# Reassignment of PSUM banks, output units and aided units, with the waits, feature step and pool order that go with them

A Trainium2 kernel in raw Bass, reviewed for correctness before it was run.

## The reference

~~~python
import numpy as np
import jax
import jax.numpy as jnp
def _softmax(x, axis=-1):
    return jax.nn.softmax(x, axis=axis)
def _gelu(x):
    return jax.nn.gelu(x, approximate=True)
def _silu(x):
    return jax.nn.silu(x)
def _sigmoid(x):
    return jax.nn.sigmoid(x)
def _layernorm(x, axis=-1, eps=1e-05):
    m = jnp.mean(x, axis=axis, keepdims=True)
    v = jnp.var(x, axis=axis, keepdims=True)
    return (x - m) / jnp.sqrt(v + eps)
def _scatter_add(tgt, idx, src, axis=0):
    return tgt.at[idx].add(src)
def _segment_sum(src, seg, n):
    return jax.ops.segment_sum(src, seg, n)
kernel_name = 'mk_conv_preact_d1_conv_nchw512_r2_c320a2'
def setup_inputs(seed: int=0):
    np.random.seed(seed)
    _w = jnp.asarray
    def _rec_inputs():
        import jax
        import jax.numpy as jnp
        _gk = jax.random.key(seed)
        x = -9.26e-05 + 0.9999 * jax.random.normal(jax.random.fold_in(_gk, 1), (32, 256, 48, 48), jnp.float32)
        return x
    x = _rec_inputs()
    def _L0_conv_setup():
        import jax, jax.numpy as jnp
        import numpy as np
        K = 3
        M = 4
        key = jax.random.key(seed)
        ks = jax.random.split(key, 10)
        N, C, H, W = (32, 256, 48, 48)
        Cm = C // M
        P = 256
        sc = 0.05
        x = jax.random.normal(ks[0], (N, C, H, W), jnp.float32)
        Wc = jax.random.normal(ks[1], (Cm, C), jnp.float32) * sc
        bc = jax.random.normal(ks[2], (Cm,), jnp.float32) * sc
        Wkk = jax.random.normal(ks[3], (K * K,), jnp.float32) * sc
        bkk = jax.random.normal(ks[4], (K * K,), jnp.float32) * sc
        Wck = jax.random.normal(ks[5], (Cm, 2), jnp.float32) * sc
        bck = jax.random.normal(ks[6], (Cm,), jnp.float32) * sc
        b_ad = jax.random.normal(ks[7], (Cm,), jnp.float32) * sc
        Wf = jax.random.normal(ks[8], (P, Cm), jnp.float32) * sc
        bf = jax.random.normal(ks[9], (P,), jnp.float32) * sc
        return {'x': x, 'Wc': Wc, 'bc': bc, 'Wkk': Wkk, 'bkk': bkk, 'Wck': Wck, 'bck': bck, 'b_ad': b_ad, 'Wf': Wf, 'bf': bf}
    _L0_conv_all = _L0_conv_setup()
    _L0_conv_in = {k: v for k, v in _L0_conv_all.items() if k in ('Wc', 'bc', 'Wkk', 'bkk', 'Wck', 'bck', 'b_ad', 'Wf', 'bf')}
    del _L0_conv_all
    return {'x': x, 'L0_conv_Wc': _L0_conv_in['Wc'], 'L0_conv_bc': _L0_conv_in['bc'], 'L0_conv_Wkk': _L0_conv_in['Wkk'], 'L0_conv_bkk': _L0_conv_in['bkk'], 'L0_conv_Wck': _L0_conv_in['Wck'], 'L0_conv_bck': _L0_conv_in['bck'], 'L0_conv_b_ad': _L0_conv_in['b_ad'], 'L0_conv_Wf': _L0_conv_in['Wf'], 'L0_conv_bf': _L0_conv_in['bf']}
def reference(x, L0_conv_Wc, L0_conv_bc, L0_conv_Wkk, L0_conv_bkk, L0_conv_Wck, L0_conv_bck, L0_conv_b_ad, L0_conv_Wf, L0_conv_bf):
    import jax
    import jax.numpy as jnp
    def _L0_conv_ref(x, Wc, bc, Wkk, bkk, Wck, bck, b_ad, Wf, bf):
        import jax, jax.numpy as jnp
        import numpy as np
        K = 3
        M = 4
        N, C, H, W = x.shape
        Cm = Wc.shape[0]
        k = K
        pad = (k - 1) // 2
        f = jax.nn.relu(jnp.einsum('oc,nchw->nohw', Wc, x) + bc[None, :, None, None])
        gk1 = jax.nn.relu(jnp.mean(x, axis=(2, 3)) @ Wc.T + bc)
        g_kern = (gk1[:, :, None] * Wkk[None, None, :] + bkk[None, None, :]).reshape(N, Cm, k, k)
        xm = x.reshape(N, C, k, H // k, k, W // k).max(axis=(3, 5))
        sk = jax.nn.relu(jnp.einsum('oc,nckl->nokl', Wc, xm) + bc[None, :, None, None])
        gs = jnp.stack([g_kern, sk], axis=2)
        dynW = jax.nn.relu(jnp.einsum('oj,ncjkl->nockl', Wck, gs) + bck[None, :, None, None, None])
        def conv_one(fn, wn):
            return jax.lax.conv_general_dilated(fn[None], wn, window_strides=(1, 1), padding=[(pad, pad), (pad, pad)])[0]
        y = jax.vmap(conv_one)(f, dynW) + b_ad[None, :, None, None]
        out = jnp.einsum('oc,nchw->nohw', Wf, y) + bf[None, :, None, None]
        return out
    def _gn(v, G=32, eps=1e-05):
        B_, C_, H_, W_ = v.shape
        g = v.reshape(B_, G, C_ // G, H_, W_)
        m = jnp.mean(g, axis=(2, 3, 4), keepdims=True)
        s = jnp.var(g, axis=(2, 3, 4), keepdims=True)
        return ((g - m) / jnp.sqrt(s + eps)).reshape(v.shape)
    def _ln_c(v, eps=1e-06):
        m = jnp.mean(v, axis=1, keepdims=True)
        s = jnp.var(v, axis=1, keepdims=True)
        return (v - m) / jnp.sqrt(s + eps)
    def _ln_t(v, eps=1e-05):
        m = jnp.mean(v, axis=-1, keepdims=True)
        s = jnp.var(v, axis=-1, keepdims=True)
        return (v - m) / jnp.sqrt(s + eps)
    def _to_tokens(v):
        B_, C_, H_, W_ = v.shape
        return v.reshape(B_, C_, H_ * W_).transpose(0, 2, 1)
    def _from_tokens(t, like):
        B_, C_, H_, W_ = like.shape
        return t.transpose(0, 2, 1).reshape(B_, C_, H_, W_)
    x = x + _L0_conv_ref(_gn(x), L0_conv_Wc, L0_conv_bc, L0_conv_Wkk, L0_conv_bkk, L0_conv_Wck, L0_conv_bck, L0_conv_b_ad, L0_conv_Wf, L0_conv_bf)
    return x
_drawn_inputs = setup_inputs
def setup_inputs(seed=0):
    import zlib
    import numpy as np
    out = dict(_drawn_inputs(seed))
    spreads = {}
    factors = {'L0_conv_bc': 4.168,
     'L0_conv_Wkk': 64.0,
     'L0_conv_bkk': 8.0,
     'L0_conv_b_ad': 8.0,
     'L0_conv_bf': 4.329}
    for name, (base, spread) in spreads.items():
        noise = np.random.default_rng([zlib.crc32(name.encode()), seed]).standard_normal(out[name].shape)
        drawn = base * np.exp(spread * noise) if base else spread * noise
        out[name] = jnp.asarray(drawn.astype(out[name].dtype))
    for name, factor in factors.items():
        out[name] = (out[name] * factor).astype(out[name].dtype)
    return out
~~~

## The kernel before

This version passed the check below.

Parts that the change does not touch are left out, as marked.

~~~python
from contextlib import ExitStack
import numpy as np
import concourse.bass as bass
import concourse.mybir as mybir
from concourse.alu_op_type import AluOpType as ALU
ACT = mybir.ActivationFunctionType
F32 = mybir.dt.float32
F16 = mybir.dt.float16
BF16 = mybir.dt.bfloat16
I32 = mybir.dt.int32
AX = mybir.AxisListType
P = 128
HALVES = 2
SIDE = 48
PIX = SIDE * SIDE
C = P * HALVES
CM = 64
K = 3
TAPS = K * K
TERMS = 3
BLOCK = SIDE // K
GROUP = 8
EPS = 1e-5
HROWS = SIDE // 2
HPIX = HROWS * SIDE
CHUNKS = 3
CROWS = HROWS // CHUNKS
CPIX = CROWS * SIDE
MAIN_ROWS = 10
MAIN = MAIN_ROWS * SIDE
REST_ROWS = HROWS - 2 * MAIN_ROWS
REST = REST_ROWS * SIDE
STACK_ROWS = 2 * (REST_ROWS + 1)
LEFT = 2
PITCH = LEFT + SIDE + 2
RING = 7
AHEAD = 5
MEAN, NEG = TAPS, TAPS + 1
FEATS = TAPS + 2
SQ = FEATS
STATS = FEATS + 1
ROOM = 16
HPAD = HPIX + ROOM
XN_BOUND = 136.0
F16_SAFE = 30000.0
EXPONENT_BITS = 0x7F800000
BANK = 512
CONV_BANKS = (0, 1)
F_BANK = 2
STATS_BANK = 7
KK_AT = 16
SHARED_AT = 32
SHARED = 4
OUT_UNITS = ((0, 0, 5), (0, 1, 2), (0, 2, 5), (1, 0, 2), (1, 2, 5), (1, 1, SHARED))
AIDED = (0, 3)
DIRECT = (1, 2, 4, 5)
LAST_UNITS = ((0, 2, 2), (1, 2, 5), (0, 0, 2), (0, 1, 5), (1, 0, 0), (1, 1, SHARED))
LAST_AIDED = 2
EARLY = 2
UNAIDED = 1
PIECES = ((0, MAIN, 0), (MAIN, MAIN, HPAD + REST), (2 * MAIN, REST, 2 * MAIN))
def count(images, add, per=1):
    return images * per + add
def wait(eng, sem, images, add=0, per=1):
    if count(images, add, per) > 0:
        eng.wait_ge(sem, count(images, add, per))
CONST_COLS = {
    "wc_t": HALVES * CM,
    "wf_t": HALVES * P,
    "bc": 1,
    "b_ad": 1,
    "bf": HALVES,
# ... lines 73 to 79 left out
def build(nc, x, consts, out):
    N = x.shape[0]
    assert N > RING
    ctx = ExitStack()
    with ctx:
        def sb(name, shape, dt=F32):
            return ctx.enter_context(nc.sbuf_tensor(name, shape, dt))
        def sem(name):
            return ctx.enter_context(nc.semaphore(name))
# ... lines 89 to 103 left out
        X = sb("X", [P, RING * HALVES * 2 * HPAD + 2 * BLOCK * SIDE])
# ... lines 105 to 122 left out
        Y = sb("Y", [P, 2, HPIX])
        ps = ctx.enter_context(nc.psum_tensor("ps", [P, 8, BANK], F32))
# ... lines 125 to 163 left out
        DYN_STEPS, NORM_STEPS, UNITS = 4, 3, len(OUT_UNITS)
        def inside(i):
            return 0 <= i < N
        def half(u, t):
            return (u * HALVES + t) * 2 * HPAD
        def pixels(u, t):
            at = half(u, t)
            return X[:, at:at + 2 * HPAD].rearrange("p (s f) -> p s f", s=2)[:, :, 0:HPIX]
        def wait_loaded(eng, u, lap, t):
            eng.wait_ge(loaded[u][t], (lap + 1) * 16)
        def squares_known(n):
            return 2 * n + 2 if n <= EARLY else n + EARLY + 3
        def means_known(n):
            return 2 * n + 1 if n <= EARLY + 1 else squares_known(n - 1)
        def aided(n, k):
            return n >= UNAIDED and k in AIDED
        def results(n, k):
            if n < UNAIDED:
                return UNITS * n + k + 1
            before = UNITS * UNAIDED + len(DIRECT) * (n - UNAIDED)
            return before + (DIRECT.index(k) + 1 if n < N - 1 else k + 1 - (k > LAST_AIDED))
        def evacuations(n, k):
            return len(AIDED) * (n - UNAIDED) + (AIDED.index(k) + 1 if n < N - 1 else 1)
        def wait_left(eng, n, k):
            if aided(n, k):
                eng.wait_ge(evacuated, evacuations(n, k))
            else:
                eng.wait_ge(result, results(n, k))
        def wait_last_left(eng, k):
            if k == LAST_AIDED:
                eng.wait_ge(evacuated, evacuations(N - 1, k))
            else:
                eng.wait_ge(result, results(N - 1, k))
        def unit_out(u, t, piece):
            _, width, at = PIECES[piece]
            at += half(u, t)
            pitch = width if piece < 2 else width + ROOM
            return X[:, at:at + 2 * pitch].rearrange("p (b f) -> p b f", b=2)[:, :, 0:width]
        def unit_banks(bank):
            if bank == SHARED:
                return (SHARED, STATS_BANK), SHARED_AT
            return (bank, bank + 1), 0
        def unit_psum(piece, bank):
            (a, b), at = unit_banks(bank)
            return ps[:, a:b + 1:b - a, at:at + PIECES[piece][1]]
        def rest_bank(n):
            return 5 if n == 0 else 4 if n == N - 1 else 3
        def unit_lone(t):
            return lone[:, t, :].rearrange("p (b f) -> p b f", b=2)
        block = ctx.enter_context(nc.Block())
        @block.sync
        def _(sp):
            def load(n, t):
                u, lap = n % RING, n // RING
                wait(sp, stored[u][t], lap, per=16)
                sp.dma_start(pixels(u, t), xd[n, :, t, :].rearrange("p (s f) -> p s f", s=2)) \
                    .then_inc(loaded[u][t], 16)
            def store(n, t):
                sp.wait_ge(result, results(n, 2 if t == 0 else 5))
                if aided(n, 3 * t):
                    sp.wait_ge(added, evacuations(n, 3 * t))
                sp.dma_start(od[n, :, t, :].rearrange("p (s f) -> p s f", s=2), pixels(n % RING, t)) \
                    .then_inc(stored[n % RING][t], 16)
            def store_last(k):
                t, piece, _ = LAST_UNITS[k]
                _, width, _ = PIECES[piece]
                at = (0, PIX - 2 * MAIN, 2 * MAIN)[piece]
                if k == LAST_AIDED:
                    sp.wait_ge(added, evacuations(N - 1, k))
                else:
                    wait_last_left(sp, k)
                sp.dma_start(od[N - 1, :, t, at:at + 2 * width].rearrange("p (b f) -> p b f", b=2),
                             unit_out((N - 1) % RING, t, piece)).then_inc(stored[(N - 1) % RING][t], 16)
            def stack_rows(f, part, n):
                u, lap = n % RING, n // RING
                if inside(n):
                    if part == 0:
                        sp.wait_ge(f_evac, count(n, 1, 2))
                    else:
                        sp.wait_ge(flo_ready, count(n, 1))
                    lanes = slice(CM * part, CM * (part + 1))
                    some = REST_ROWS + 1
                    sp.dma_start(stack[lanes, n % 2, 0:some, :], f[0:CM, n % 2, HROWS + 1 - some:HROWS + 1, :]) \
                        .then_inc(stacked[u], 16)
                    sp.dma_start(stack[lanes, n % 2, some:STACK_ROWS, :], f[CM:P, n % 2, 1:1 + some, :]) \
                        .then_inc(stacked[u], 16)
            load(0, 0)
            load(0, 1)
            sp.dma_start(const[:], consts).then_inc(const_in, 16)
            for n in range(1, AHEAD):
                load(n, 0)
# ... lines 255 to 268 left out
            for b in range(RING):
                for t in range(HALVES):
                    pieces = len(LAST_UNITS) // HALVES if b == (N - 1) % RING else 1
                    sp.wait_ge(stored[b][t], 16 * (len(range(b, N, RING)) + pieces - 1))
        @block.gpsimd
        def _(pool):
# ... lines 275 to 278 left out
            pool.wait_ge(weights_ready, 1)
            def add_to_x(n, k, t, piece, bank):
                out = unit_out(n % RING, t, piece)
                pool.wait_ge(evacuated, evacuations(n, k))
                nc.gpsimd.tensor_tensor(out, out, unit_lone(t), ALU.add).then_inc(added, 1)
            def add_x(k, n):
                if inside(n) and n < N - 1 and aided(n, k):
                    add_to_x(n, k, *OUT_UNITS[k])
            def add_x_last():
                add_to_x(N - 1, LAST_AIDED, *LAST_UNITS[LAST_AIDED])
            def weight_sums(n):
                u, lap = n % RING, n // RING
                if not inside(n):
                    return
                pool.wait_ge(gains_ready, count(n, 1))
                wait(pool, dyn_lo_ready, n)
                w0 = ck[:, 0:1, :].to_broadcast([P, TAPS, CM])
                w1 = ck[:, 1:2, :].to_broadcast([P, TAPS, CM])
                b0 = ck[:, 2:3, :].to_broadcast([P, TAPS, CM])
                g = pool_g[:, n % 2, :].unsqueeze(2).to_broadcast([P, TAPS, CM])
                s = mean_act[:, n % 2, 0:TAPS].unsqueeze(2).to_broadcast([P, TAPS, CM])
                nc.gpsimd.tensor_tensor(dyn_a[:], w0, g, ALU.mult).then_inc(dyn_step, 1)
                nc.gpsimd.tensor_tensor(dyn_b[:], w1, s, ALU.mult).then_inc(dyn_step, 1)
                pool.wait_ge(dyn_step, count(n, 2, DYN_STEPS))
                nc.gpsimd.tensor_tensor(dyn_a[:], dyn_a[:], dyn_b[:], ALU.add).then_inc(dyn_step, 1)
                pool.wait_ge(dyn_step, count(n, 3, DYN_STEPS))
                nc.gpsimd.tensor_tensor(dyn_a[:], dyn_a[:], b0, ALU.add).then_inc(dyn_step, 1)
            def f_low(n):
                u, lap = n % RING, n // RING
                if inside(n):
                    pool.wait_ge(f_evac, count(n, 2, 2))
                    inner = (slice(None), n % 2, slice(1, 1 + HROWS), slice(LEFT, LEFT + SIDE))
                    nc.gpsimd.tensor_tensor(f_lo[inner], f32[:], f_hi[inner], ALU.subtract) \
                        .then_inc(flo_ready, 1)
            weight_sums(0)
            f_low(0)
            weight_sums(1)
            f_low(1)
            for i in range(1, N):
                add_x(0, i - 1)
                weight_sums(i + 1)
                f_low(i + 1)
                add_x(3, i - 1)
            add_x_last()
        @block.scalar
        def _(act):
            act.wait_ge(pads_zero, 1)
            nc.scalar.activation(spare[:, 1:2], spare[:, 0:1], ACT.Sqrt)
            def leave(n, k, t, piece, bank):
                wait(act, added, evacuations(n, k) - 2)
                act.wait_ge(out_mm, count(n, k + 1, UNITS))
                nc.scalar.activation(unit_lone(t), unit_psum(piece, bank), ACT.Identity,
                                     bias=out_bias[:, t:t + 1]).then_inc(evacuated, 1)
            def unit(k, n):
                if inside(n) and n < N - 1 and aided(n, k):
                    leave(n, k, *OUT_UNITS[k])
            def unit_last():
                leave(N - 1, LAST_AIDED, *LAST_UNITS[LAST_AIDED])
            def y_main_last():
                act.wait_ge(main_mm, N)
                nc.scalar.activation(Y[:, (N - 1) % 2, MAIN:2 * MAIN], ps[:, CONV_BANKS[1], 0:MAIN],
                                     ACT.Identity).then_inc(y_last, 1)
            def square_sum(t, n):
                u, lap = n % RING, n // RING
                if inside(n):
                    act.wait_ge(neg_ready, count(n, 1))
                    wait(act, squares, n, t - 1, HALVES)
                    nc.scalar.activation(unused[:, t], pixels(u, t), ACT.Square,
                                         scale=1.0 / SIDE, bias=neg_mean[:, n % 2, 1:2],
                                         accum_out=feats[:, (n + 1) % 2, t, SQ:SQ + 1]).then_inc(squares, 1)
            def channel_mean(t, n):
                u, lap = n % RING, n // RING
                if inside(n):
                    wait_loaded(act, u, lap, t)
                    wait(act, squares, n, t - 1, HALVES)
                    if n == 0:
                        act.wait_ge(pads_zero, 2)
                    wait(act, feats_read, n, -1)
                    nc.scalar.activation(unused[:, t], pixels(u, t), ACT.Identity, scale=1.0 / PIX,
                                         accum_out=feats[:, n % 2, t, MEAN:MEAN + 1]).then_inc(means, 1)
            def deviation(n):
                u, lap = n % RING, n // RING
                if inside(n):
                    act.wait_ge(var_ready, count(n, 1))
                    nc.scalar.activation(norm[:, n % 2, 1:2], norm[:, n % 2, 0:1], ACT.Sqrt) \
                        .then_inc(std_ready, 1)
            def f_out(n):
# ... lines 366 to 368 left out
                act.wait_ge(relu_ready, count(n, 1))
                wait(act, rest_mm, n, -1)
                if n == 0:
                    act.wait_ge(pads_zero, 4)
# ... lines 373 to 376 left out
                nc.scalar.activation(rows.rearrange("p (b r) w -> p b r w", b=CHUNKS), src, ACT.Relu,
                                     bias=bias).then_inc(f_evac, 1)
                wait(act, flo_ready, n)
                nc.scalar.activation(f32[:].rearrange("p (b r) w -> p b r w", b=CHUNKS), src, ACT.Relu,
                                     bias=bias).then_inc(f_evac, 1)
            def weights_high(n):
                u, lap = n % RING, n // RING
                if inside(n):
                    act.wait_ge(dyn_step, count(n, DYN_STEPS, DYN_STEPS))
                    wait(act, rest_mm, n, -1)
                    nc.scalar.activation(dyn_hi[:, n % 2], dyn_a[:], ACT.Relu).then_inc(dyn_hi_ready, 1)
            channel_mean(0, 0)
# ... lines 389 to 396 left out
            square_sum(0, 1)
            square_sum(1, 1)
            deviation(1)
            channel_mean(0, 2)
            channel_mean(1, 2)
            f_out(1)
            weights_high(1)
            for i in range(1, EARLY):
                square_sum(0, i + 1)
                square_sum(1, i + 1)
                unit(0, i - 1)
                deviation(i + 1)
                channel_mean(0, i + 2)
                channel_mean(1, i + 2)
                f_out(i + 1)
                unit(3, i - 1)
                weights_high(i + 1)
            square_sum(0, EARLY + 1)
            square_sum(1, EARLY + 1)
            channel_mean(0, EARLY + 2)
            channel_mean(1, EARLY + 2)
            for i in range(EARLY, N):
                unit(0, i - 1)
                deviation(i + 1)
                square_sum(0, i + 2)
                square_sum(1, i + 2)
                f_out(i + 1)
                unit(3, i - 1)
                weights_high(i + 1)
                channel_mean(0, i + 3)
                channel_mean(1, i + 3)
            y_main_last()
            unit_last()
        @block.vector
        def _(dve):
            done = [0]
            def link(ins):
                done[0] += 1
                ins.then_inc(setup_dve, 1)
                dve.wait_ge(setup_dve, done[0])
            def pow2_below(col):
                c = bnd[:, col:col + 1].bitcast(I32)
                link(nc.vector.tensor_scalar(c, c, EXPONENT_BITS, None, ALU.bitwise_and))
            def magnitudes():
                dve.wait_ge(const_in, 16)
                link(nc.vector.scalar_tensor_tensor(out=wc_abs[:], in0=wct[:], scalar=-1.0, in1=wct[:],
                                                    op0=ALU.mult, op1=ALU.max))
                link(nc.vector.scalar_tensor_tensor(out=bc_abs[:], in0=bcr[:], scalar=-1.0, in1=bcr[:],
                                                    op0=ALU.mult, op1=ALU.max))
                link(nc.vector.tensor_reduce(bnd[:, 6:8], kk[:], AX.X, ALU.max, apply_absolute_value=True))
                link(nc.vector.tensor_reduce(bnd[:, 8:11], ck[:], AX.X, ALU.max, apply_absolute_value=True))
            def f_bounds():
                dve.wait_ge(bound_mm, 1)
                link(nc.vector.scalar_tensor_tensor(out=f_bound[:], in0=ps[:, 0, 0:CM], scalar=XN_BOUND, in1=bc_abs[:],
                                                    op0=ALU.mult, op1=ALU.add))
                link(nc.vector.tensor_reduce(bnd[:, 2:3], f_bound[:], AX.X, ALU.max))
                link(nc.vector.tensor_scalar(bnd[:, 3:4], bnd[:, 2:3], 1e-20, 1.0 / F16_SAFE, ALU.max, ALU.mult))
                link(nc.vector.reciprocal(bnd[:, 4:5], bnd[:, 3:4]))
                pow2_below(4)
                link(nc.vector.reciprocal(bnd[:, 5:6], bnd[:, 4:5]))
                link(nc.vector.tensor_scalar(wct[:], wct[:], bnd[:, 4:5], None, ALU.mult))
                link(nc.vector.tensor_scalar(bcs[:], bcs[:], bnd[:, 4:5], None, ALU.mult))
            def weight_bounds():
# ... lines 460 to 469 left out
            def scaled_weights():
# ... lines 471 to 476 left out
                nc.vector.tensor_copy(pst[:, KK_AT:KK_AT + TAPS], kk[:, 1, :]).then_inc(weights_ready, 1)
            def leave(n, k, t, piece, bank):
                dve.wait_ge(out_mm, count(n, k + 1, UNITS))
                out = unit_out(n % RING, t, piece)
                nc.vector.scalar_tensor_tensor(out=out, in0=unit_psum(piece, bank), scalar=out_bias[:, t:t + 1],
                                               in1=out, op0=ALU.add, op1=ALU.add).then_inc(result, 1)
            def unit(k, n):
                if inside(n) and n < N - 1 and not aided(n, k):
                    leave(n, k, *OUT_UNITS[k])
            def unit_last(k):
                leave(N - 1, k, *LAST_UNITS[k])
            def gains(n):
                u, lap = n % RING, n // RING
                if inside(n):
                    dve.wait_ge(f_mm, count(n, 1, CHUNKS))
                    wait(dve, f_evac, n, -2, 2)
                    wait(dve, dyn_step, n, 2 - 2 * DYN_STEPS, DYN_STEPS)
                    proj = ps[:, F_BANK + CHUNKS - 1, CPIX:CPIX + FEATS]
                    nc.vector.tensor_scalar(f_bias[:, n % 2:n % 2 + 1], proj[:, NEG:NEG + 1], bcs[:], None,
# ... lines 496 to 499 left out
                    nc.vector.scalar_tensor_tensor(out=pool_g[:, n % 2, :], in0=kk[:, 0, :],
                                                   scalar=mean_act[:, n % 2, MEAN:MEAN + 1],
                                                   in1=pst[:, KK_AT:KK_AT + TAPS], op0=ALU.mult, op1=ALU.add) \
                        .then_inc(gains_ready, 1)
            def begin_maxima(t, n):
                if n == 0:
# ... lines 506 to 518 left out
            def middle_maxima(t, n):
                u = n % RING
                if inside(n):
# ... lines 522 to 524 left out
                    nc.vector.tensor_reduce(
                        feats[:, n % 2, t, K:2 * K],
                        X[:, at:at + 2 * pitch].rearrange("p (k f) -> p k f", k=2)[:, :, 0:rows]
                        .rearrange("p k (h l w) -> p l k h w", h=BLOCK // 2, l=K),
                        AX.XYZ, ALU.max).then_inc(maxima, 1)
# ... lines 530 to 532 left out
            def y_main_out(n):
                u, lap = n % RING, n // RING
                if inside(n):
                    dve.wait_ge(main_mm, count(n, 1))
                    banks = 2 if n < N - 1 else 1
                    nc.vector.tensor_copy(Y[:, n % 2, 0:banks * MAIN].rearrange("p (b f) -> p b f", b=banks),
                                          ps[:, 0:banks, 0:MAIN]).then_inc(y_main, 1)
            def y_rest_out(n):
                u, lap = n % RING, n // RING
                if inside(n):
                    dve.wait_ge(rest_mm, count(n, 1))
                    nc.vector.tensor_copy(Y[:, n % 2, 2 * MAIN:HPIX], ps[:, rest_bank(n), 0:REST]) \
                        .then_inc(y_rest, 1)
            def variance(n):
                u, lap = n % RING, n // RING
                if inside(n):
                    dve.wait_ge(stats_mm, squares_known(n))
                    nc.vector.tensor_scalar(norm[:, n % 2, 0:1], pst[:, 1:2], pst[:, 3:4], EPS,
                                            ALU.add, ALU.add).then_inc(var_ready, 1)
            def normalise(n):
                u, lap = n % RING, n // RING
                if inside(n):
                    dve.wait_ge(std_ready, count(n, 1))
                    var, std, r0, e, half = (norm[:, n % 2, q:q + 1] for q in range(5))
                    nc.vector.reciprocal(r0, std).then_inc(norm_step, 1)
                    dve.wait_ge(norm_step, count(n, 1, NORM_STEPS))
                    nc.vector.scalar_tensor_tensor(out=e, in0=r0, scalar=var, in1=r0,
                                                   op0=ALU.mult, op1=ALU.mult).then_inc(norm_step, 1)
                    dve.wait_ge(norm_step, count(n, 2, NORM_STEPS))
                    nc.vector.tensor_scalar(half, e, -0.5, 1.5, ALU.mult, ALU.add).then_inc(norm_step, 1)
                    dve.wait_ge(norm_step, count(n, 3, NORM_STEPS))
                    wait(dve, f_mm, n, -CHUNKS, CHUNKS)
                    nc.vector.tensor_scalar(wcn_t[:, n % 2], wct[:], r0, half, ALU.mult, ALU.mult) \
                        .then_inc(wcn_ready, 1)
            def negate_mean(n):
                u, lap = n % RING, n // RING
                if inside(n):
                    dve.wait_ge(stats_mm, means_known(n))
                    wait(dve, squares, n, -HALVES, HALVES)
                    nc.vector.scalar_tensor_tensor(out=neg_mean[:, n % 2], in0=pst[:, 0:1].to_broadcast([P, 2]),
                                                   scalar=pst[:, 2:3], in1=neg_scale[:],
                                                   op0=ALU.add, op1=ALU.mult).then_inc(neg_ready, 1)
            def features(n):
                u, lap = n % RING, n // RING
                if inside(n):
                    dve.wait_ge(neg_ready, count(n, 1))
                    dve.wait_ge(maxima, count(n, 2 * HALVES, 2 * HALVES))
                    at = half(u, 0)
                    room = X[:, at:at + HALVES * 2 * HPAD].rearrange("p (t s f) -> p t s f", t=HALVES, s=2)
                    nc.vector.tensor_scalar(
                        room[:, :, :, HPIX:HPIX + FEATS],
                        feats[:, n % 2, :, 0:FEATS].unsqueeze(2).to_broadcast([P, HALVES, 2, FEATS]),
                        neg_mean[:, n % 2, 0:1], None, ALU.add).then_inc(feats_read, 1)
            def weights_low(n):
                u, lap = n % RING, n // RING
                if inside(n):
                    dve.wait_ge(dyn_hi_ready, count(n, 1))
                    nc.vector.scalar_tensor_tensor(out=dyn_lo[:, n % 2].rearrange("p k o -> p (k o)"),
# ... lines 591 to 597 left out
            f_bounds()
            features(0)
            weight_bounds()
            variance(0)
            normalise(0)
            scaled_weights()
            gains(0)
            maximum(0, 1)
            negate_mean(1)
            maximum(1, 1)
            features(1)
            weights_low(0)
            maximum(0, 2)
            variance(1)
            normalise(1)
            y_main_out(0)
            gains(1)
            maximum(1, 2)
            negate_mean(2)
            features(2)
            y_rest_out(0)
            weights_low(1)
            for i in range(1, N - 1):
                middle_maxima(0, i + 2)
                middle_maxima(1, i + 2)
                variance(i + 1)
                if i >= EARLY:
                    negate_mean(i + 2)
                normalise(i + 1)
                unit(0, i - 1)
                unit(1, i - 1)
                gains(i + 1)
                outer_maxima(0, i + 2)
                if i < EARLY:
                    negate_mean(i + 2)
                outer_maxima(1, i + 2)
                features(i + 2)
                unit(2, i - 1)
                unit(3, i - 1)
                y_main_out(i)
                unit(4, i - 1)
                unit(5, i - 1)
                weights_low(i + 1)
                y_rest_out(i)
            unit(1, N - 2)
            y_rest_out(N - 1)
            unit(2, N - 2)
            unit(4, N - 2)
            unit(5, N - 2)
            unit_last(0)
            unit_last(1)
            y_main_out(N - 1)
            for k in (3, 4, 5):
                unit_last(k)
        @block.tensor
        def _(pe):
            def setup():
                pe.wait_ge(const_in, 16)
                for t in range(HALVES):
                    mm = nc.tensor.matmul(ps[:, 0, CM + t:CM + t + 1], wft[0:CM, t, :], bads[0:CM, :],
                                          start=True, stop=True)
                mm.then_inc(bias_mm, 1)
                group_means(0)
                pe.wait_ge(setup_dve, 1)
                for t in range(HALVES):
                    mm = nc.tensor.matmul(ps[:, 0, 0:CM], ones[:], wc_abs[:, t, :],
                                          start=(t == 0), stop=(t == HALVES - 1))
                mm.then_inc(bound_mm, 1)
            def conv_main(term, n):
                u, lap = n % RING, n // RING
                if not inside(n):
                    return
                if term == 0:
                    pe.wait_ge(f_evac, count(n, 1, 2))
                    pe.wait_ge(dyn_hi_ready, count(n, 1))
                    wait(pe, y_main, n)
                    if n == 0:
                        pe.wait_ge(weights_ready, 1)
                else:
                    pe.wait_ge(dyn_lo_ready if term == 1 else flo_ready, count(n, 1))
                w, f = ((dyn_hi, f_hi), (dyn_lo, f_hi), (dyn_hi, f_lo))[term]
                for tap in range(TAPS):
                    dy, dx = divmod(tap, K)
                    for q, h in ((0, 0), (1, 1), (0, 1), (1, 0)):
                        lanes = slice(CM * q, CM * (q + 1))
                        r = REST_ROWS * q + MAIN_ROWS * h + dy
                        mm = nc.tensor.matmul(
                            ps[CM * h:CM * (h + 1), CONV_BANKS[q], 0:MAIN],
                            w[lanes, n % 2, tap, :],
                            f[lanes, n % 2, r:r + MAIN_ROWS, LEFT - 1 + dx:LEFT - 1 + dx + SIDE],
                            start=(term == 0 and tap == 0), stop=(term == TERMS - 1 and tap == TAPS - 1))
                if term == TERMS - 1:
                    mm.then_inc(main_mm, 1)
            def conv_rest(n):
                u, lap = n % RING, n // RING
                if not inside(n):
                    return
                pe.wait_ge(dyn_lo_ready, count(n, 1))
                if n > 0:
                    pe.wait_ge(f_evac, count(min(n + 1, N - 1), 2, 2))
                if 0 < n < N - 1:
                    wait_left(pe, n - 1, 3)
                pe.wait_ge(stacked[u], (lap + 1) * 64)
                for w, lanes in ((dyn_hi, slice(0, P)), (dyn_lo, slice(0, CM))):
                    for tap in range(TAPS):
                        dy, dx = divmod(tap, K)
                        for h in range(2):
                            r = REST_ROWS * h + dy
                            mm = nc.tensor.matmul(
                                ps[CM * h:CM * (h + 1), rest_bank(n), 0:REST],
                                w[lanes, n % 2, tap, :],
                                stack[lanes, n % 2, r:r + REST_ROWS, LEFT - 1 + dx:LEFT - 1 + dx + SIDE],
                                start=(w is dyn_hi and tap == 0), stop=(w is dyn_lo and tap == TAPS - 1))
                mm.then_inc(rest_mm, 1)
            def project_f(n):
                u, lap = n % RING, n // RING
                if not inside(n):
                    return
                pe.wait_ge(wcn_ready, count(n, 1))
                pe.wait_ge(feats_read, count(n, 1))
                wait(pe, f_evac, n, 0, 2)
                wait(pe, relu_ready, n)
                if inside(n - 3):
                    wait_left(pe, n - 3, 5)
                for c in reversed(range(CHUNKS)):
                    width = CPIX + FEATS if c == CHUNKS - 1 else CPIX
                    if c == 1 and inside(n - 2):
                        wait_left(pe, n - 2, 1)
                    for t in range(HALVES):
                        for h in range(2):
                            at = half(u, t) + HPAD * h + CPIX * c
                            mm = nc.tensor.matmul(ps[CM * h:CM * (h + 1), F_BANK + c, 0:width],
                                                  wcn_t[:, n % 2, t, :], X[:, at:at + width],
                                                  start=(t == 0), stop=(t == HALVES - 1))
                    mm.then_inc(f_mm, 1)
            def product(n, k, t, piece, bank):
                at, width, _ = PIECES[piece]
                banks, col = unit_banks(bank)
                for q in range(2):
                    lanes = slice(CM * q, CM * (q + 1))
                    mm = nc.tensor.matmul(ps[:, banks[q], col:col + width], wft[lanes, t, :],
                                          Y[lanes, n % 2, at:at + width],
                                          start=True, stop=True)
                mm.then_inc(out_mm, 1)
            def unit(k, n):
                if not inside(n) or n == N - 1:
                    return
                f_left = count(min(n + 2, N - 1), 2, 2)
                if k == 0:
                    pe.wait_ge(y_main, count(n, 1))
                    if n == 0:
                        pe.wait_ge(y_rest, 1)
                    else:
                        wait_left(pe, n - 1, 5)
                if k == 1:
                    pe.wait_ge(y_rest, count(n, 1))
                    pe.wait_ge(f_evac, count(n + 1, 2, 2))
                    if n > 0:
                        wait_left(pe, n - 1, 3)
                if k == 2:
                    pe.wait_ge(y_rest, count(n, 1))
                    wait_left(pe, n, 0)
                if k == 3:
                    pe.wait_ge(f_evac, f_left)
                    wait_left(pe, n, 1)
                if k == 4:
                    wait_left(pe, n, 2)
                if k == 5:
                    pe.wait_ge(f_evac, f_left)
                    if n == N - 2:
                        pe.wait_ge(y_rest, N)
                    if n > 0:
                        wait_left(pe, n - 1, 5)
                product(n, k, *OUT_UNITS[k])
            def unit_last(k):
                if k == 0:
                    pe.wait_ge(y_rest, N)
                    wait_left(pe, N - 2, 3)
                if k == 1:
                    wait_left(pe, N - 2, 5)
                if k == 2:
                    pe.wait_ge(y_main, N)
                    wait_last_left(pe, 0)
                if k == 3:
                    pe.wait_ge(y_last, 1)
                    wait_last_left(pe, 1)
                if k == 5:
                    wait_left(pe, N - 2, 5)
                product(N - 1, k, *LAST_UNITS[k])
            def group_means(n):
                pe.wait_ge(means, count(n, HALVES, HALVES))
                wait(pe, gains_ready, n)
                wait(pe, neg_ready, n)
                wait(pe, var_ready, n)
                nc.tensor.matmul(pst[:, 0:3:2], gsum[:], feats[:, n % 2, :, MEAN],
                                 start=True, stop=True).then_inc(stats_mm, 1)
            def group_squares(n):
                pe.wait_ge(squares, count(n, HALVES, HALVES))
                wait(pe, var_ready, n)
                nc.tensor.matmul(pst[:, 1:4:2], gsum[:], feats[:, (n + 1) % 2, :, SQ],
                                 start=True, stop=True).then_inc(stats_mm, 1)
            def group_sums(n):
                if inside(n):
                    pe.wait_ge(squares, count(n, HALVES, HALVES))
                    pe.wait_ge(means, count(min(n + 1, N - 1), HALVES, HALVES))
                    pe.wait_ge(var_ready, count(n - 1, 1))
                    pe.wait_ge(neg_ready, count(n, 1))
                    nc.tensor.matmul(pst[:, 0:4], gsum[:], feats[:, (n + 1) % 2, :, MEAN:SQ + 1:SQ - MEAN],
                                     start=True, stop=True).then_inc(stats_mm, 1)
            setup()
# ... lines 808 to 849 left out
def kernel(x, L0_conv_Wc, L0_conv_bc, L0_conv_Wkk, L0_conv_bkk, L0_conv_Wck, L0_conv_bck,
# ... lines 851 to 878 left out
    args = [nc.dram_tensor(k, a.shape, mybir.dt.from_np(a.dtype), kind="ExternalInput").ap()
            for k, a in arrays.items()]
    out = nc.dram_tensor("out", (n, C, PIX), F32, kind="ExternalOutput").ap()
# ... lines 882 to 885 left out
~~~

## The change

The change moves the statistics to bank 5, so that every output unit uses two adjacent banks, and after image 0 gives banks 6 and 7 wholly to output units. The short shared unit becomes unit 3 in banks 4 and 5, and unit 4 becomes the second unit that ScalarE evacuates. After image 0 the remainder convolution always uses bank 4. Waits are redrawn to match, `features` runs one iteration later, and Pool does the next image's weights before its additions to x.

~~~diff
--- before.py
+++ after.py
@@ -46,16 +46,16 @@
 EXPONENT_BITS = 0x7F800000
 BANK = 512
 CONV_BANKS = (0, 1)
 F_BANK = 2
-STATS_BANK = 7
+STATS_BANK = 5
 KK_AT = 16
 SHARED_AT = 32
 SHARED = 4
-OUT_UNITS = ((0, 0, 5), (0, 1, 2), (0, 2, 5), (1, 0, 2), (1, 2, 5), (1, 1, SHARED))
-AIDED = (0, 3)
-DIRECT = (1, 2, 4, 5)
-LAST_UNITS = ((0, 2, 2), (1, 2, 5), (0, 0, 2), (0, 1, 5), (1, 0, 0), (1, 1, SHARED))
+OUT_UNITS = ((0, 0, 6), (0, 1, 2), (0, 2, 6), (1, 2, SHARED), (1, 0, 2), (1, 1, 6))
+AIDED = (0, 4)
+DIRECT = (1, 2, 3, 5)
+LAST_UNITS = ((0, 2, 2), (1, 2, SHARED), (0, 0, 2), (0, 1, 6), (1, 0, 0), (1, 1, SHARED))
 LAST_AIDED = 2
 EARLY = 2
 UNAIDED = 1
 PIECES = ((0, MAIN, 0), (MAIN, MAIN, HPAD + REST), (2 * MAIN, REST, 2 * MAIN))
@@ -198,17 +198,15 @@
             _, width, at = PIECES[piece]
             at += half(u, t)
             pitch = width if piece < 2 else width + ROOM
             return X[:, at:at + 2 * pitch].rearrange("p (b f) -> p b f", b=2)[:, :, 0:width]
-        def unit_banks(bank):
-            if bank == SHARED:
-                return (SHARED, STATS_BANK), SHARED_AT
-            return (bank, bank + 1), 0
+        def unit_at(bank):
+            return SHARED_AT if bank == SHARED else 0
         def unit_psum(piece, bank):
-            (a, b), at = unit_banks(bank)
-            return ps[:, a:b + 1:b - a, at:at + PIECES[piece][1]]
+            at = unit_at(bank)
+            return ps[:, bank:bank + 2, at:at + PIECES[piece][1]]
         def rest_bank(n):
-            return 5 if n == 0 else 4 if n == N - 1 else 3
+            return 6 if n == 0 else 4
         def unit_lone(t):
             return lone[:, t, :].rearrange("p (b f) -> p b f", b=2)
         block = ctx.enter_context(nc.Block())
         @block.sync
@@ -219,10 +217,10 @@
                 sp.dma_start(pixels(u, t), xd[n, :, t, :].rearrange("p (s f) -> p s f", s=2)) \
                     .then_inc(loaded[u][t], 16)
             def store(n, t):
                 sp.wait_ge(result, results(n, 2 if t == 0 else 5))
-                if aided(n, 3 * t):
-                    sp.wait_ge(added, evacuations(n, 3 * t))
+                if aided(n, AIDED[t]):
+                    sp.wait_ge(added, evacuations(n, AIDED[t]))
                 sp.dma_start(od[n, :, t, :].rearrange("p (s f) -> p s f", s=2), pixels(n % RING, t)) \
                     .then_inc(stored[n % RING][t], 16)
             def store_last(k):
                 t, piece, _ = LAST_UNITS[k]
@@ -314,12 +312,12 @@
             f_low(0)
             weight_sums(1)
             f_low(1)
             for i in range(1, N):
-                add_x(0, i - 1)
                 weight_sums(i + 1)
                 f_low(i + 1)
-                add_x(3, i - 1)
+                add_x(0, i - 1)
+                add_x(4, i - 1)
             add_x_last()
         @block.scalar
         def _(act):
             act.wait_ge(pads_zero, 1)
@@ -408,9 +406,9 @@
                 deviation(i + 1)
                 channel_mean(0, i + 2)
                 channel_mean(1, i + 2)
                 f_out(i + 1)
-                unit(3, i - 1)
+                unit(4, i - 1)
                 weights_high(i + 1)
             square_sum(0, EARLY + 1)
             square_sum(1, EARLY + 1)
             channel_mean(0, EARLY + 2)
@@ -420,9 +418,9 @@
                 deviation(i + 1)
                 square_sum(0, i + 2)
                 square_sum(1, i + 2)
                 f_out(i + 1)
-                unit(3, i - 1)
+                unit(4, i - 1)
                 weights_high(i + 1)
                 channel_mean(0, i + 3)
                 channel_mean(1, i + 3)
             y_main_last()
@@ -555,10 +553,9 @@
                     dve.wait_ge(std_ready, count(n, 1))
                     var, std, r0, e, half = (norm[:, n % 2, q:q + 1] for q in range(5))
                     nc.vector.reciprocal(r0, std).then_inc(norm_step, 1)
                     dve.wait_ge(norm_step, count(n, 1, NORM_STEPS))
-                    nc.vector.scalar_tensor_tensor(out=e, in0=r0, scalar=var, in1=r0,
-                                                   op0=ALU.mult, op1=ALU.mult).then_inc(norm_step, 1)
+                    nc.vector.tensor_scalar(e, var, r0, r0, ALU.mult, ALU.mult).then_inc(norm_step, 1)
                     dve.wait_ge(norm_step, count(n, 2, NORM_STEPS))
                     nc.vector.tensor_scalar(half, e, -0.5, 1.5, ALU.mult, ALU.add).then_inc(norm_step, 1)
                     dve.wait_ge(norm_step, count(n, 3, NORM_STEPS))
                     wait(dve, f_mm, n, -CHUNKS, CHUNKS)
@@ -613,14 +610,14 @@
             y_main_out(0)
             gains(1)
             maximum(1, 2)
             negate_mean(2)
-            features(2)
             y_rest_out(0)
             weights_low(1)
             for i in range(1, N - 1):
                 middle_maxima(0, i + 2)
                 middle_maxima(1, i + 2)
+                features(i + 1)
                 variance(i + 1)
                 if i >= EARLY:
                     negate_mean(i + 2)
                 normalise(i + 1)
@@ -630,9 +627,8 @@
                 outer_maxima(0, i + 2)
                 if i < EARLY:
                     negate_mean(i + 2)
                 outer_maxima(1, i + 2)
-                features(i + 2)
                 unit(2, i - 1)
                 unit(3, i - 1)
                 y_main_out(i)
                 unit(4, i - 1)
@@ -641,9 +637,9 @@
                 y_rest_out(i)
             unit(1, N - 2)
             y_rest_out(N - 1)
             unit(2, N - 2)
-            unit(4, N - 2)
+            unit(3, N - 2)
             unit(5, N - 2)
             unit_last(0)
             unit_last(1)
             y_main_out(N - 1)
@@ -716,10 +712,9 @@
                 pe.wait_ge(wcn_ready, count(n, 1))
                 pe.wait_ge(feats_read, count(n, 1))
                 wait(pe, f_evac, n, 0, 2)
                 wait(pe, relu_ready, n)
-                if inside(n - 3):
-                    wait_left(pe, n - 3, 5)
+                wait(pe, y_rest, n, -1)
                 for c in reversed(range(CHUNKS)):
                     width = CPIX + FEATS if c == CHUNKS - 1 else CPIX
                     if c == 1 and inside(n - 2):
                         wait_left(pe, n - 2, 1)
@@ -731,12 +726,12 @@
                                                   start=(t == 0), stop=(t == HALVES - 1))
                     mm.then_inc(f_mm, 1)
             def product(n, k, t, piece, bank):
                 at, width, _ = PIECES[piece]
-                banks, col = unit_banks(bank)
+                col = unit_at(bank)
                 for q in range(2):
                     lanes = slice(CM * q, CM * (q + 1))
-                    mm = nc.tensor.matmul(ps[:, banks[q], col:col + width], wft[lanes, t, :],
+                    mm = nc.tensor.matmul(ps[:, bank + q, col:col + width], wft[lanes, t, :],
                                           Y[lanes, n % 2, at:at + width],
                                           start=True, stop=True)
                 mm.then_inc(out_mm, 1)
             def unit(k, n):
@@ -749,41 +744,39 @@
                         pe.wait_ge(y_rest, 1)
                     else:
                         wait_left(pe, n - 1, 5)
                 if k == 1:
-                    pe.wait_ge(y_rest, count(n, 1))
                     pe.wait_ge(f_evac, count(n + 1, 2, 2))
                     if n > 0:
-                        wait_left(pe, n - 1, 3)
+                        wait_left(pe, n - 1, 4)
                 if k == 2:
                     pe.wait_ge(y_rest, count(n, 1))
                     wait_left(pe, n, 0)
                 if k == 3:
                     pe.wait_ge(f_evac, f_left)
+                    pe.wait_ge(var_ready, count(min(n + 2, N - 1), 1))
+                    pe.wait_ge(neg_ready, count(min(n + 3, N - 1), 1) if n + 1 >= EARLY else n + 3)
+                    pe.wait_ge(gains_ready, count(min(n + 2, N - 1), 1))
+                if k == 4:
+                    pe.wait_ge(f_evac, f_left)
                     wait_left(pe, n, 1)
-                if k == 4:
+                if k == 5:
                     wait_left(pe, n, 2)
-                if k == 5:
-                    pe.wait_ge(f_evac, f_left)
-                    if n == N - 2:
-                        pe.wait_ge(y_rest, N)
-                    if n > 0:
-                        wait_left(pe, n - 1, 5)
                 product(n, k, *OUT_UNITS[k])
             def unit_last(k):
                 if k == 0:
                     pe.wait_ge(y_rest, N)
+                    wait_left(pe, N - 2, 4)
+                if k == 1:
                     wait_left(pe, N - 2, 3)
-                if k == 1:
-                    wait_left(pe, N - 2, 5)
                 if k == 2:
                     pe.wait_ge(y_main, N)
                     wait_last_left(pe, 0)
                 if k == 3:
                     pe.wait_ge(y_last, 1)
+                    wait_left(pe, N - 2, 5)
+                if k == 5:
                     wait_last_left(pe, 1)
-                if k == 5:
-                    wait_left(pe, N - 2, 5)
                 product(N - 1, k, *LAST_UNITS[k])
             def group_means(n):
                 pe.wait_ge(means, count(n, HALVES, HALVES))
                 wait(pe, gains_ready, n)
~~~

## The check

The check is the build for the chip, then a run in the instruction-level simulator with its race detector on. The run must end, and the outputs must be finite and agree with the reference within bounds. The ways it can end:

A. it passes
B. a data race: two accesses to the same memory (SBUF, PSUM or DRAM) that nothing orders, a PSUM bank conflict among them
C. a semaphore race: a wait that different increments can meet, or an increment or clear that is not ordered with a wait and can change what the wait sees
D. deadlock or hang: instructions wait on each other for ever, whether the build finds the cycle, the simulator stops, or the run times out
E. NaN or inf turns up in an output or on the way
F. wrong values: finite, but they differ from the reference by more than the check allows
G. a read of memory that was never written or still holds another tile's data, or an access out of bounds
H. the build refuses the kernel: no space, an operand or instruction that the hardware rules do not allow, or a check of the builder such as low-precision accumulation
I. the chip stops the program with an error

## The review, before the run

**Bank 4, steady state.** Its users are now chunk 2 of `project_f`, unit 3 and `conv_rest`.
- `project_f(n)` waits `wait(pe, y_rest, n, -1)`, so image n-2's remainder has been read.
- Unit 3 of n-2 waits `f_evac` and `gains_ready` of image n. That covers ScalarE's reads and the `proj` read at columns 384:395.
- `conv_rest(n-1)` waits `wait_left(pe, n - 1, 3)`, here unit 3 of n-2.
- The cycle closes for 0 < n < N-1. Image 0 uses bank 6, and unit 0 of image 0 waits `y_rest` 1.

**Bank 4, last image: least trust.** `rest_bank(N-1)` is 4, and unit 3 of N-2 also writes bank 4. The remainder covers columns 0:192 and unit 3 covers 32:224, on all 128 partitions.

Two waits are absent. `conv_rest` still says `if 0 < n < N - 1`, so image N-1 does not wait for unit 3. The old shared unit had `if n == N - 2: pe.wait_ge(y_rest, N)`. That line is gone, and the new `k == 3` branch waits only on `f_evac`, `var_ready`, `neg_ready` and `gains_ready`.

The PE tail is not shown, but the old version limits its order. VectorE runs `unit(1, N-2)`, `y_rest_out(N-1)`, `unit(2, N-2)`. Old unit 4 on PE waited for unit 2 to leave, so `conv_rest(N-1)` must come before unit 4 on PE. `out_mm` counts fix the unit order.
- If `conv_rest(N-1)` comes before unit 3, unit 3 overwrites bank 4 with nothing ordering it after VectorE's `y_rest_out(N-1)` read. For n = N-2 its waits ask for N of `var_ready`, `neg_ready` and `gains_ready`, all reached by VectorE's iteration N-2. Unit 2's waits (`y_rest` N-1 and unit 0 left) do not help.
- If it comes between units 3 and 4, it overwrites unit 3's result. VectorE reads that result only after `y_rest_out(N-1)` and unit 2.

The first order leaves a PE write and a VectorE read of the same bytes unordered. The first `y_rest` N wait is in `unit_last(0)`, which is too late.

There may be a second hole. `conv_rest(N-2)` and `conv_rest(N-1)` now share bank 4, where the old banks were 3 and 4. `dyn_lo_ready` N comes just before `y_rest_out(N-2)` on VectorE, and unit 1 lost its `y_rest` wait. If `conv_rest(N-1)` sits between units 1 and 2, nothing orders it after that read either.

**Bank 5.** Unit 3 shares it with the statistics. Its waits cover `variance(n+2)`, `gains(n+2)`, and `negate_mean(n+3)` from `EARLY` on. For n = 0 it stops at `negate_mean(2)`. That is safe if `group_means(3)` follows unit 3 on PE, which cannot be seen here. Later `group_sums` should follow unit 0's wait for unit 5 of the previous image, as before.

**Banks 2, 3, 6, 7.** Unit 1 waits for unit 4 of n-1, and unit 4 waits for unit 1 and the f evacuation. Units 0, 2 and 5 chain through 5 of n-1, 0 and 2. The last units wait for units 4, 3 and 5 of N-2. Safe.

**Counts.** VectorE issues direct units 1, 2, 3, 5, matching `DIRECT`. `store` uses `AIDED[t]`. `lone` still alternates halves, so `evacuations - 2` fits.

**`features`.** `features(2)` to `features(N-1)` still run once each. Two later `maxima` increments may be queued before its wait, but they come from the same in-order engine. `feats` alternates by parity, and `channel_mean(i+3)` needs only `features(i+1)`. No cycle.

**Pool order.** ScalarE's wait on `added` needs only the previous image's addition, so no deadlock appears.

**Numerics and operands.** `tensor_scalar(e, var, r0, r0, ...)` computes var·r0². Both pointer scalars are fp32, which meets the equal-dtype rule of the Trainium skill's "VectorE: DVE Perf Modes". 32 + 480 = 512 fits a bank.

Chances: A 9, B 79, C 2, D 3, E 1, F 4, G 1, H 1, I 0.

Forecast: B

## The result

The version failed with a data race.

~~~text
PsumBankConflict: PSUM bank conflict (core 0): PE WRITE(ps) and the earlier DVE READ(ps) both use PSUM bank 5, partitions 0-31, and nothing orders them: the earlier instruction is DVE instruction #77 and engine PE is only synchronized with DVE instructions through #75. Two engines may not access one 2048-byte PSUM bank within the same 32-partition quadrant at the same time, reads included and whether or not their bytes overlap (here partitions 0-127 on DVE and 0-127 on PE): the bank is one single-ported RAM per partition and the hardware does not arbitrate. On trn2 the NEFF runs to completion and NRT reports TRAINIUM_NC_ERROR_TYPE_PSUM_COLLISION (NRT_EXEC_COMPLETED_WITH_ERR, code 1004), a colliding read can return corrupted data and a colliding Activation or DVE write is mostly dropped; measured for every pairing of a PE write, an Activation read or write and a DVE read or write in one block, clean across quadrants and across banks. Order the two with a semaphore wait, or put them on different banks. (neuron-cc's scheduler fences such pairs, in a pass concourse does not run; Tile serializes the accesses to each PSUM bank.)
Prior Instruction I-2160 : DVE TensorScalarPtr wait:S[squares]>=4 out=[dt.float32@neg_mean_set+2:[[4, 128], [1, 2]]] in=[dt.float32@ps_set+2560:[[4096, 128], [0, 2]], dt.float32@ps_set+2562:[[4096, 128], [1, 1]], dt.float32@const_set+790:[[920, 128], [1, 2]]] op0=AluOpType.add reverse0=False op1=AluOpType.mult reverse1=False apply_transpose=False is_tensor_scalar_addr=False is_scalar_tensor_tensor=True is_tensor_tensor_scan=False negate_second_output=False  update:S[neg_ready]++1
Current Instruction I-3883 :  PE Matmult out=[dt.float32@ps_set+2592:[[4096, 128], [1, 192]]] in=[dt.float32@Y_set+148416:[[2304, 64], [1, 192]], dt.float32@const_set+59136:[[920, 64], [1, 128]]] start_tensor_calc=True stop_tensor_calc=True tile_size=(64, 128) tile_position=(64, 0)  update:S[out_mm]++1
~~~

## The repair

A later version passed the same check. Against the failing version:

~~~diff
--- before.py
+++ after.py
@@ -687,18 +687,20 @@
             def conv_rest(n):
                 u, lap = n % RING, n // RING
                 if not inside(n):
                     return
                 pe.wait_ge(dyn_lo_ready, count(n, 1))
                 if n > 0:
                     pe.wait_ge(f_evac, count(min(n + 1, N - 1), 2, 2))
                 if 0 < n < N - 1:
                     wait_left(pe, n - 1, 3)
+                if n == N - 1:
+                    pe.wait_ge(y_rest, n)
                 pe.wait_ge(stacked[u], (lap + 1) * 64)
                 for w, lanes in ((dyn_hi, slice(0, P)), (dyn_lo, slice(0, CM))):
                     for tap in range(TAPS):
                         dy, dx = divmod(tap, K)
                         for h in range(2):
                             r = REST_ROWS * h + dy
                             mm = nc.tensor.matmul(
                                 ps[CM * h:CM * (h + 1), rest_bank(n), 0:REST],
                                 w[lanes, n % 2, tap, :],
@@ -747,20 +749,22 @@
                 if k == 1:
                     pe.wait_ge(f_evac, count(n + 1, 2, 2))
                     if n > 0:
                         wait_left(pe, n - 1, 4)
                 if k == 2:
                     pe.wait_ge(y_rest, count(n, 1))
                     wait_left(pe, n, 0)
                 if k == 3:
                     pe.wait_ge(f_evac, f_left)
+                    if n == N - 2:
+                        pe.wait_ge(y_rest, N)
                     pe.wait_ge(var_ready, count(min(n + 2, N - 1), 1))
-                    pe.wait_ge(neg_ready, count(min(n + 3, N - 1), 1) if n + 1 >= EARLY else n + 3)
+                    pe.wait_ge(neg_ready, count(min(n + 3, N - 1), 1))
                     pe.wait_ge(gains_ready, count(min(n + 2, N - 1), 1))
                 if k == 4:
                     pe.wait_ge(f_evac, f_left)
                     wait_left(pe, n, 1)
                 if k == 5:
                     wait_left(pe, n, 2)
                 product(n, k, *OUT_UNITS[k])
             def unit_last(k):
                 if k == 0:
~~~

## Which parts matter

Each of these was run through the same check:

- only the part of the repair at lines 696 to 696 (from `pe.wait_ge(stacked[u], (lap + 1) * 64)`) of the failing version: failed with a data race, as before
- only the part of the repair at lines 756 to 757 (from `pe.wait_ge(var_ready, count(min(n + 2, N - 1), 1))`) of the failing version: failed with a data race, as before

## Why

**The reported pair.** The DVE instruction waits `S[squares]>=4`. In `negate_mean` that wait is `wait(dve, squares, n, -HALVES, HALVES)`, or 2n - 2, so n = 3. It reads elements 2560 and 2562 of `ps`, columns 0 and 2 of bank 5, where `STATS_BANK = 5` now puts the statistics.

The matmul writes from element 2592, bank 5 column 32, for 192 columns. Its moving operand starts at 148416 = 64·2304 + 960, so lanes 64 on, parity 0, piece 2. Its stationary operand starts at column 256, so t = 1. Among `OUT_UNITS` that is unit 3, `(1, 2, SHARED)`, for an even image. The last image has N = 32, parity 1, so it is excluded.

**The missing order.** Unit 3's branch has this line:

`pe.wait_ge(neg_ready, count(min(n + 3, N - 1), 1) if n + 1 >= EARLY else n + 3)`

`count(3, 1)` is 4, because `negate_mean(m)` makes the count m + 1. For n = 0, n + 1 is below `EARLY` = 2, so the wait is for 3, which `negate_mean(2)` already meets. The waits for n = 1 and later use `count` and were right, which places the fault at image 0.

Unit 3's other waits ask for image 2's `var_ready`, `gains_ready` and `f_evac`. On VectorE in trip i = 1, `gains(2)` comes before `outer_maxima(0, 3)`, and `negate_mean(3)` follows that. So PE's knowledge stops at `gains(2)`. That fits "only synchronized with DVE instructions through #75" against a read at #77, though the body of `outer_maxima` is left out.

The read waits `stats_mm` 7, from `group_means(3)`. Since the read came first in the run, that matmul must precede unit 3 of image 0 on PE, so PE program order did not order the pair either.

**The repair.** Dropping the `else n + 3` arm makes the wait 4 for n = 0, which only `negate_mean(3)` can meet. This orders the write after the read, so it cures the reported race. The run of the other part alone, without this line, still failed.

**A second race.** The run with only lines 756 to 757 includes that cure and still failed, so the wait added in `conv_rest` is also needed. `rest_bank` now returns 4 for both N-2 and N-1, where it used to return 3 and 4. For n = N-1 `conv_rest` skips `wait_left(pe, n - 1, 3)`. Its `dyn_lo_ready` wait ends at `weights_low(N-1)`, just before `y_rest_out(N-2)` on VectorE. The matmul could overwrite bank 4, columns 0 to 191, during that read. `pe.wait_ge(y_rest, n)` waits for the read. That run's message is not printed, so the exact pair is inferred from the one wait that was missing.

**The third line.** `if n == N - 2: pe.wait_ge(y_rest, N)` restores a guard the change deleted with the old shared unit. The repaired kernel ends, and `y_rest_out(N-1)` needs `conv_rest(N-1)`, so on PE that convolution precedes unit 3 of N-2. Without the line, none of unit 3's visible waits reaches `y_rest_out(N-1)`, and both use bank 4. By the code this is a third real race. No run isolates it, because the line was tested only together with the `neg_ready` change.

None of these repairs touches `features`, the Pool order or the `tensor_scalar` in `normalise`.

## On a chip

It could do harm. The Trainium skill's "PSUM — Partial Sum Buffer" says that two engines on one bank and quadrant at once raise `PSUM_COLLISION`, even at disjoint columns, and that colliding reads return wrong data, so image 3's mean could be spoiled. For this pair, whose columns are disjoint, that needs the two accesses to overlap in time, which nothing shown measures for this kernel. The bank 4 pairs share columns, so there a write that lands before the read would be enough.

## The review in hindsight

The forecast B was right. The review put most weight on bank 4 at the last image. Its "second hole", `conv_rest(N-1)` against the read in `y_rest_out(N-2)`, fits the wait that the runs show to be necessary. Its missing `y_rest` N guard came back in the repair, though no run tested it alone.

The race reported first was in bank 5. The review found the weak wait, "For n = 0 it stops at `negate_mean(2)`", and then set it aside with "That is safe if `group_means(3)` follows unit 3 on PE, which cannot be seen here." The condition was correct, and the PE calling order that decides it is left out. The visible code did show that this is the only trip one short of `count(min(n + 3, N - 1), 1)`, and that `negate_mean(3)` runs on VectorE after every VectorE step that unit 3 waits for. That made it worth ranking beside bank 4.

## What to carry to other kernels

When a PSUM bank gains a new user, list the last read or write in its quadrants by every old user on another engine and check that some wait of the new writer's engine, at or before the write, reaches that instruction, disjoint columns included. Evaluate special-case wait values with numbers for the first and last trips, where an off-by-one count hides behind a correct steady state. When two stages move onto one bank, look for waits that were deleted or that skip the end trips. After one race is found, check the other shared banks too: here two separate parts of the repair were each necessary.
